# A change to a kernel

A Trainium2 kernel in raw Bass. Each change is traced through the code before it is run; then its result is given, and at the end why.

## The inputs

The reference program's inputs, by name, type and shape:

~~~text
x: float32 [8, 512, 256]
ctx_1024: float32 [8, 512, 256]
L0_attn_Wk: float32 [128, 256]
L0_attn_bk: float32 [128]
L0_attn_Wv: float32 [128, 256]
L0_attn_bv: float32 [128]
L0_attn_Wq: float32 [128, 256]
L0_attn_bq: float32 [128]
L0_attn_Wo: float32 [256, 128]
L0_attn_bo: float32 [256]
L0_xattn_w_q: float32 [256, 256]
L0_xattn_b_q: float32 [256]
L0_xattn_w_k: float32 [256, 256]
L0_xattn_b_k: float32 [256]
L0_xattn_w_v: float32 [256, 256]
L0_xattn_b_v: float32 [256]
L0_xattn_w_o: float32 [256, 256]
L0_xattn_b_o: float32 [256]
L0_ffn_W_qkv: float32 [256, 768]
L0_ffn_b_qkv: float32 [768]
L0_ffn_W_gate: float32 [256, 8]
L0_ffn_b_gate: float32 [8]
L0_ffn_W_experts: float32 [8, 256, 256]
L0_ffn_b_experts: float32 [8, 256]
~~~

## The kernel

This version passes the check below. Parts that the changes do not touch are left out, as marked.

~~~python
from contextlib import ExitStack
import concourse.bass as bass
from concourse import mybir
F32 = mybir.dt.float32
I32 = mybir.dt.int32
F32R = mybir.dt.float32r
ALU = mybir.AluOpType
ACT = mybir.ActivationFunctionType
AX_X = mybir.AxisListType.X
P = 128
B, T, D = 8, 512, 256
DC = D // P
TB = T // P
MEM = 128
H, HD = 16, 16
G, HG = 4, 4
E = 8
TERMS = 3
ROWS = TERMS * HD
VW = HD + 4
SHIFT = 2
SIDES = 2
PAIRS = H // SIDES
HALF = PAIRS // DC
RING = 3
Q_PART = (0, 0, 1)
K_PART = (0, 1, 0)
EPS = 1e-5
DECAY, RATE = 0.99, 0.01
A_AT = [0, 512, 896, 1152]
PHASES = [("C", 0)] + [ph for n in range(B - 1) for ph in (("C", n + 1), ("S", n))] + [("S", B - 1)]
PHASE = {ph: p for p, ph in enumerate(PHASES)}
SLOTS = G * TB
MAX_LEAD = 6
GROUPS = G * len(PHASES)
LIN_FIRST = {"q1": (-23, 0), "k1": (-23, 1), "v1": (-22, 0), "s0": (-22, 1), "s1": (-21, 0), "s23": (-21, 1),
             "o1": (-20, 0), "y01": (-19, 0), "y23": (-19, 1), "kc0": (-18, 0), "cv0": (-18, 0), "x0": (-17, 1),
             "x1": (-16, 0), "cv1": (-16, 1), "qc0": (-15, 0), "kc1": (-15, 1), "qc1": (-14, 0),
             "stats01": (-19, 1), "stats23": (-18, 0), "aggr": (-18, 0), "root": (-18, 0), "apply01": (-18, 0),
             "apply23": (-18, 0),
             "x_bias": (-21, 0), "x1_bias": (-17, 0), "load_xT": (-21, 1), "load_x": (-16, 0), "load_ctx": (-13, 0)}
LIN_SECOND = {"q1": (-6, 1), "k1": (-5, 1), "v1": (-4, 1), "s0": (-3, 0), "s1": (-2, 0), "s23": (-1, 0),
              "o1": (0, 1), "y01": (1, 0), "y23": (2, 0), "kc0": (2, 1), "x0": (5, 0), "x1": (5, 0), "qc0": (6, 1),
              "cv0": (7, 1), "cv1": (8, 1), "kc1": (10, 1), "qc1": (11, 1),
              "stats01": (2, 0), "stats23": (3, 0), "aggr": (3, 0), "root": (3, 1), "apply01": (4, 0), "apply23": (4, 1),
              "x_bias": (-4, 0), "x1_bias": (24, 0), "load_xT": (-3, 0), "load_x": (5, 0), "load_ctx": (13, 0)}
LIN = {"q1": (-36, 1), "k1": (-35, 1), "v1": (-34, 1), "s0": (-27, 0), "s1": (-25, 0), "s23": (-24, 0),
       "o1": (-23, 1), "y01": (-21, 0), "y23": (-20, 0), "x0": (-17, 0), "x1": (-16, 0), "kc0": (-14, 1),
       "qc0": (-13, 1), "cv0": (-9, 1), "cv1": (-8, 1), "kc1": (-6, 1), "qc1": (-5, 1),
       "stats01": (-20, 0), "stats23": (-19, 0), "aggr": (-19, 1), "root": (-18, 0), "apply01": (-18, 1),
       "apply23": (-17, 0),
       "x_bias": (-27, 0), "x1_bias": (7, 0), "load_xT": (-33, 0), "load_x": (-17, 1), "load_ctx": (-1, 0)}
MID_LONG = {"hT0": (19, 0), "hT1": (20, 0), "cy0": (21, 1), "cy1": (22, 1), "x2T0": (27, 0), "x2T1": (28, 0),
            "gate": (29, 0), "combT": (32, 0), "be0": (33, 0), "be1": (36, 0), "k3c0": (34, 1), "q3c0": (35, 1),
            "v3a": (38, 1), "v3b": (39, 1), "k3c1": (42, 1), "q3c1": (43, 1),
            "stats01": (22, 1), "stats23": (23, 1), "aggr": (24, 0), "root": (24, 1), "apply01": (25, 1),
            "apply23": (26, 0), "g_exp": (30, 0), "choose": (30, 1)}
MID_SHORT = {"hT0": (19, 0), "hT1": (19, 1), "cy0": (20, 1), "cy1": (20, 1), "x2T0": (22, 1), "x2T1": (22, 1),
             "k3c0": (23, 0), "q3c0": (23, 1), "gate": (24, 0), "k3c1": (27, 1), "q3c1": (28, 1), "v3a": (29, 1),
             "v3b": (31, 1), "combT": (32, 0), "be0": (33, 0), "be1": (36, 0),
             "stats01": (21, 0), "stats23": (21, 0), "aggr": (21, 0), "root": (21, 1), "apply01": (22, 0),
             "apply23": (22, 0), "g_exp": (25, 0), "choose": (25, 0)}
LAST = {"sum": (3, 0), "stats01": (4, 0), "stats23": (4, 1), "aggr": (5, 0), "root": (5, 1), "apply01": (7, 0),
        "apply23": (8, 0), "out": (9, 0)}
MOE_LONG = [(s, 1) for s in (31, 32, 33, 36, 37, 40, 44, 45, 46, 47, 48, 49, 52)] + [(55, 0), (56, 0), (57, 1)]
MOE_FIRST = [(25, 1), (26, 1), (27, 0), (28, 0), (29, 0), (30, 1), (31, 0), (32, 1), (33, 0), (33, 1), (36, 1), (37, 0),
             (39, 0), (40, 0), (41, 0), (41, 1)]
MOE_LAST_BUT_ONE = [(s, 1) for s in (31, 32, 33, 36, 37, 40, 41)] + [(44, 0)] + \
                   [(s, 1) for s in (44, 45, 46, 47, 48, 49, 50, 51)]
MOE_LAST = [(s, 1) for s in (25, 26, 30)] + [(s, 1) for s in range(32, 45)]
MOE_ENTRIES = TB * E // 2 + 2
UNITS_LIN = ("q1", "k1", "v1", "s0", "s1", "s23", "o1", "y01", "y23", "x0", "x1", "kc0", "qc0", "cv0", "cv1", "kc1", "qc1")
UNITS_MID = ("hT0", "hT1", "cy0", "cy1", "x2T0", "x2T1", "k3c0", "q3c0", "gate", "k3c1", "q3c1", "v3a", "v3b",
             "combT", "be0", "be1")
FIRST_HALF, LAST_HALF = 2 * -23, 2 * (SLOTS * len(PHASES) + 10)
def start_of(kind, n):
    return SLOTS * PHASE[kind, n]
def lin_table(n):
    return LIN_FIRST if n == 0 else LIN_SECOND if n == 1 else LIN
def lin_at(task, n):
    slot, half = lin_table(n)[task]
    return 2 * (slot + (start_of("C", n) if n >= 2 else 0)) + half
def mid_at(task, n):
    slot, half = (MID_SHORT if n in (0, B - 1) else MID_LONG)[task]
    return 2 * (slot + start_of("C", n)) + half
def last_at(task, n):
    slot, half = LAST[task]
    return 2 * (slot + start_of("S", n) + SLOTS) + half
def moe_at(n, k):
    table = MOE_FIRST if n == 0 else MOE_LAST if n == B - 1 else MOE_LAST_BUT_ONE if n == B - 2 else MOE_LONG
    slot, half = table[k]
    return 2 * (slot + start_of("C", n)) + half
def plan_units():
    halves = {t: [] for t in range(FIRST_HALF, LAST_HALF + 1)}
    for g in range(GROUPS):
        halves[2 * (4 * g - 2)].append(("shift", g))
    for g in range(GROUPS):
        halves[2 * (4 * g + 6)].append(("heads", g))
    for n in range(B):
        for k in range(TB * E // 2):
            halves[moe_at(n, k)].append((f"moe{k}", n))
    for n in range(B):
        for task in UNITS_MID:
            halves[mid_at(task, n)].append((task, n))
    for n in range(B):
        for task in UNITS_LIN:
            halves[lin_at(task, n)].append((task, n))
    assert max(len(units) for units in halves.values()) <= 2
    return halves
UNITS = plan_units()
ORDER = [unit for t in sorted(UNITS) for unit in UNITS[t]]
PLACE = {unit: u for u, unit in enumerate(ORDER)}
SPLITS = ("kc0", "kc1", "qc0", "qc1", "k3c0", "k3c1", "q3c0", "q3c1")
def own_signal(task):
    return task in SPLITS or task in ("be0", "be1", "shift", "heads", "gate") or task.startswith("moe")
TAKEN = {unit: sum(not own_signal(ORDER[v][0]) for v in range(u % 2, u + 1, 2)) for u, unit in enumerate(ORDER)}
ENTRY = {}
for unit in ORDER:
    if unit[0].startswith("moe") or unit[0] in ("be0", "be1"):
        ENTRY[unit] = MOE_ENTRIES * unit[1] + sum(1 for other in ENTRY if other[1] == unit[1])
def plan_others():
    halves = {e: {t: [] for t in range(FIRST_HALF, LAST_HALF + 1)} for e in ("dve", "pool", "act", "sp")}
    for n in range(B):
        for task in ("stats01", "stats23", "aggr"):
            halves["dve"][lin_at(task, n)].append((task, 0, n))
            halves["dve"][mid_at(task, n)].append((task, 1, n))
            halves["dve"][last_at(task, n)].append((task, 2, n))
        halves["pool"][lin_at("root", n)].append(("root", 0, n))
        halves["pool"][mid_at("root", n)].append(("root", 1, n))
        for task in ("sum", "root", "apply01", "apply23"):
            halves["pool"][last_at(task, n)].append((task, 2, n))
        for task in ("apply01", "apply23"):
            halves["act"][lin_at(task, n)].append((task, 0, n))
            halves["act"][mid_at(task, n)].append((task, 1, n))
        halves["dve"][mid_at("choose", n)].append(("choose", 1, n))
        halves["act"][mid_at("g_exp", n)].append(("g_exp", 1, n))
        halves["pool"][lin_at("x_bias", n)].append(("x_bias", 0, n))
        halves["pool"][lin_at("x1_bias", n)].append(("x1_bias", 1, n))
        for c in range(DC):
            halves["pool"][mid_at(f"x2T{c}", n) + 2].append((f"x2_low{c}", 1, n))
        if n + 1 < B:
            for task in ("load_xT", "load_x", "load_ctx"):
                halves["sp"][lin_at(task, n)].append((task, n + 1))
        halves["sp"][last_at("out", n)].append(("out", n))
        for c in range(DC):
            for layer, at, names in (("C", lin_at, ("kc", "qc")), ("S", mid_at, ("k3c", "q3c"))):
                for kind, name in zip("kq", names):
                    halves["sp"][at(f"{name}{c}", n) + 1].append(("stack_" + kind, 2 * PHASE[layer, n] + c))
    for (task, n), k in ENTRY.items():
        t = mid_at(task, n) if task in ("be0", "be1") else moe_at(n, int(task[3:]))
        halves["pool"][t + 1].append((task, 1, n))
    for g in range(GROUPS):
        halves["act"][2 * (4 * g + 4) + 1].append(("oT", g, None))
        halves["sp"][2 * (4 * g - 2) + 1].insert(0, ("shift", g))
    return halves
OTHERS = plan_others()
EARLY = ("wq1", "wk1", "wv1", "bq1", "bk1", "bv1", "decay", "wo1", "bo1", "ident")
def head_tile(i):
    g, n = i // (HG * TB), i % (HG * TB)
    return g, n // (TB * SIDES), n // SIDES % TB, n % SIDES
def decoder(nc, x, xT, ctxT, w, out):
    with ExitStack() as ctx:
        def sb(name, shape, dt=F32):
            return ctx.enter_context(nc.sbuf_tensor(name, shape, dt))
        def sem(name):
            return ctx.enter_context(nc.semaphore(name))
        W = {name: sb("w_" + name, list(ap.shape)) for name, ap in w.items() if name != "we"}
        ident = W["ident"]
# ... lines 169 to 177 left out
        v1 = lin[:, 1280:1280 + TB * MEM].rearrange("p (n m) -> p n m", n=TB)
# ... lines 179 to 181 left out
        x1 = sb("x1", [P, TB, D])
        x1b = sb("x1b", [P, TB, D])
        x2 = sb("x2", [P, 2, TB, D])
# ... lines 185 to 188 left out
        ks = sb("ks", [P, RING, HALF, T])
        v2 = [sb(f"v2_{n}", [P, TB, H * VW + 32 - VW]) for n in range(2)]
        probs = sb("probs", [P, 3, SIDES, T])
        oT = sb("oT", [P, T])
        heads = sb("heads", [P, TB, D])
# ... lines 194 to 198 left out
        mv = sb("mv", [P, 3, TB, 2])
        var = sb("var", [P, 3, TB])
        rstd = sb("rstd", [P, 3, TB])
        less = sb("less", [P, 2, TB])
        drop = sb("drop", [P, 2, TB])
        power = sb("power", [P, TB])
# ... lines 205 to 215 left out
        we_stage = (probs[:].rearrange("p s h t -> p (s h t)")[:, 0:E * D],
                    x2[:].rearrange("p k n d -> p (k n d)"))
        sc = ctx.enter_context(nc.psum_tensor("sc", [P, SIDES, 512], F32))
        mx = ctx.enter_context(nc.psum_tensor("mx", [P, 3, 512], F32))
        ms = ctx.enter_context(nc.psum_tensor("ms", [P, 2, 512], F32))
        op = ctx.enter_context(nc.psum_tensor("op", [P, 512], F32))
        w_in, w_late, we_in = sem("w_in"), sem("w_late"), sem("we_in")
        scaled, we_cut, fills = sem("scaled"), sem("we_cut"), sem("fills")
        x_in, xT_in, ctx_in, y_out = sem("x_in"), sem("xT_in"), sem("ctx_in"), sem("y_out")
        stack_in = {"k": sem("stack_k_in"), "q": sem("stack_q_in")}
        shift_in = [sem(f"shift_in{n}") for n in range(2)]
        ms_t = [sem(f"ms_t{n}") for n in range(2)]
        ms_out = [sem(f"ms_out{n}") for n in range(2)]
# ... lines 229 to 233 left out
        rs, heads_out = sem("rs"), sem("heads_out")
        res_out = [sem(f"res_out{k}") for k in range(3)]
        ln_step = [sem(f"ln_step{k}") for k in range(3)]
        ln_out = [sem(f"ln_out{k}") for k in range(3)]
        xb_out, x1b_out, x2_low = sem("xb_out"), sem("x1b_out"), sem("x2_low")
        g_step, g_exp = sem("g_step"), sem("g_exp")
        moe_out, acc = sem("moe_out"), sem("acc")
        LN_STEPS = (12, 12, 10)
        G_STEPS = 12
        LATE = tuple(n for n in w if n not in EARLY and n != "we")
        block = ctx.enter_context(nc.Block())
        def unit_bank(unit):
            return ms[:, PLACE[unit] % 2, :]
        def wait_unit(eng, *unit):
            eng.wait_ge(ms_t[PLACE[unit] % 2], PLACE[unit] // 2 + 1)
        def wait_unit_out(eng, task, n):
# ... lines 250 to 255 left out
            elif task == "heads":
                eng.wait_ge(heads_out, n + 1)
            elif task == "gate":
                eng.wait_ge(g_step, G_STEPS * n + 1)
            else:
                eng.wait_ge(ms_out[PLACE[task, n] % 2], TAKEN[task, n])
        def half_stack(task, n):
            return 2 * PHASE["S" if "3" in task else "C", n] + int(task[-1])
        def stack_of(g):
            return 2 * (g // G) + g % G // 2
        @block.sync
        def _(sp):
            def load(name, n):
                if name == "load_xT":
                    if n >= 1:
                        wait_unit(sp, "v1", n - 1)
                    sp.dma_start(xT_s[:], xT[n:n + 1].rearrange("o (c p) t -> p (o c) t", p=P)).then_inc(xT_in, 16)
                elif name == "load_x":
                    if n >= 1:
                        sp.wait_ge(ln_out[0], TB * n)
                    sp.dma_start(x_s[:], x[n:n + 1].rearrange("o (n p) d -> p (o n) d", p=P)).then_inc(x_in, 16)
                else:
                    if n >= 1:
                        wait_unit(sp, "kc1", n - 1)
                        wait_unit(sp, "cv1", n - 1)
                    sp.dma_start(ctxT_s[:], ctxT[n:n + 1].rearrange("o (c p) t -> p (o c) t", p=P)).then_inc(ctx_in, 16)
            def stack(name, e):
                dst, which = (ks, K_PART) if name == "k" else (qs, Q_PART)
                sp.wait_ge(part_low[name], e + 1)
                if e >= RING:
                    sp.wait_ge(score, 2 * 8 * (e - RING + 1))
                    sp.wait_ge(max_t, 32 * (e - RING + 1))
                for side in range(SIDES):
                    for r in range(TERMS):
                        at = 64 * side + HD * r
                        sp.dma_start(dst[at:at + HD, e % RING, :, :],
                                     part[name][64 * side:64 * side + 64, which[r], :]).then_inc(stack_in[name], 16)
            def shift(g):
                sp.wait_ge(shift_out, g + 1)
                wide = HG // SIDES
                first = wide * (g % 2)
                for side in range(SIDES):
                    at = 64 * side + ROWS
                    rows = SHIFT * wide * TB
                    sp.dma_start(qs[at:at + SHIFT, stack_of(g) % RING, first:first + wide, :]
                                 .rearrange("a h (n t) -> a (h n) t", n=TB),
                                 shift_r[rows * side:rows * side + rows, g % 2, :]).then_inc(shift_in[g % 2], 16)
            def output(n):
                sp.wait_ge(ln_out[2], TB * (n + 1))
                sp.dma_start(out[n:n + 1].rearrange("o (n p) d -> p (o n) d", p=P), x2[:, n % 2, :, :]).then_inc(y_out, 16)
            sp.dma_start(W["wq1"][:], w["wq1"]).then_inc(w_in, 16)
            load("load_xT", 0)
            sp.dma_start(W["wk1"][:], w["wk1"]).then_inc(w_in, 16)
            load("load_x", 0)
            load("load_ctx", 0)
            for name in LATE:
                sp.dma_start(W[name][:], w[name]).then_inc(w_late, 16)
            for c in range(DC):
                sp.dma_start(we_stage[c], w["we"][:, c, :]).then_inc(we_in, 16)
            for t in range(FIRST_HALF, LAST_HALF + 1):
                for task, n in OTHERS["sp"][t]:
                    if task == "shift":
                        shift(n)
                    elif task in ("stack_k", "stack_q"):
                        stack(task[-1], n)
                    elif task == "out":
                        output(n)
                    else:
                        load(task, n)
            sp.wait_ge(y_out, 16 * B)
        @block.tensor
        def _(pe):
            def mm(dst, lhsT, rhs, first, last):
                return nc.tensor.matmul(dst, lhsT, rhs, start=first, stop=last, skip_group_check=True)
            def project(dst, wt, src, cols):
                for c in range(DC):
                    last = mm(dst, wt[:, c, cols], src[:, c, :], c == 0, c == DC - 1)
                return last
            def project_rows(bank, width, src, wt, cols, blocks):
                for j, t in enumerate(blocks):
                    for c in range(DC):
                        last = mm(bank[:, j * width:(j + 1) * width], src[:, c, t * P:(t + 1) * P], wt[:, c, cols],
                                  c == 0, c == DC - 1)
                return last
            def transpose_rows(bank, src, c):
                for t in range(TB):
                    last = nc.tensor.transpose(bank[:, t * P:(t + 1) * P], src[:, t, c * P:(c + 1) * P], ident[:])
                return last
            def unit(task, n):
# ... lines 345 to 354 left out
                elif task in ("s0", "s1", "s23"):
                    wait_unit_out(pe, "q1", n)
                    wait_unit_out(pe, "k1", n)
                    at = 0
                    for i in map(int, task[1:]):
# ... lines 360 to 442 left out
            def max_tiles(i):
                g, pair, t, _ = head_tile(i)
                e = stack_of(g)
                if i % 32 == 0:
                    for name in "kq":
                        pe.wait_ge(stack_in[name], 16 * TERMS * SIDES * (e + 1))
                if i >= 2:
                    pe.wait_ge(max_out, i - 1)
                for side in range(SIDES):
                    at = 64 * side
                    mm(mx[:, (i + side) % 3, :], qs[at:at + ROWS, e % RING, 2 * (g % 2) + pair, t * P:t * P + P].bitcast(F32R),
                       ks[at:at + ROWS, e % RING, 2 * (g % 2) + pair, :].bitcast(F32R), True, True).then_inc(max_t, 1)
            def scores(s, h):
                g, kb = s // TB, s % TB
# ... lines 457 to 459 left out
                if kb == 0 and h == 0:
                    pe.wait_ge(shift_in[g % 2], 16 * SIDES * (g // 2 + 1))
                for side in range(SIDES):
                    at = 64 * side
# ... lines 464 to 467 left out
            def values(s):
                g, kb = s // TB, s % TB
                p = g // G
                pe.wait_ge(exp_out, 2 * s + 2)
                if s % SLOTS == 0:
                    layer, n = PHASES[p]
                    for name in ("cv0", "cv1") if layer == "C" else ("v3a", "v3b"):
                        wait_unit_out(pe, name, n)
                if kb == 0 and g >= 1:
                    pe.wait_ge(oT_out, g)
                for j in range(HG):
                    at = (HG * (g % G) + j) * VW
                    last = mm(op[32 * j:32 * j + 32, :], v2[p % 2][:, kb, at:at + 32],
                              probs[:, (2 * s + j // 2) % 3, j % 2, :], kb == 0, kb == TB - 1)
                last.then_inc(pv, 1)
            pe.wait_ge(w_in, 16 * len(EARLY))
            for t in range(FIRST_HALF, LAST_HALF + 1):
                s, h = t // 2, t % 2
                if t == lin_at("kc0", 0):
                    pe.wait_ge(w_late, 16 * len(LATE))
                    pe.wait_ge(scaled, 4)
                if 0 <= s < SLOTS * len(PHASES):
                    scores(s, h)
                if 0 <= s + MAX_LEAD < SLOTS * len(PHASES):
                    max_tiles(4 * (s + MAX_LEAD) + 2 * h)
                if h == 0 and 1 <= s <= SLOTS * len(PHASES):
                    if s == 1:
                        pe.wait_ge(fills, 3)
                    values(s - 1)
                if h == 1:
                    for task, n in UNITS[t - 1] + UNITS[t]:
                        unit(task, n)
        @block.scalar
        def _(act):
            def copy(dst, src, bias=None):
                if bias is None:
                    return nc.scalar.activation(dst, src, ACT.Copy)
                return nc.scalar.activation(dst, src, ACT.Identity, bias=bias, scale=1.0)
            def high(task, n):
                name, c = task[0], int(task[-1])
                e = half_stack(task, n)
                bias = {"kc": W["bk2"], "qc": bq2, "k3": W["bk3"], "q3": bq3}[task[0:2]]
                if e >= 1:
                    act.wait_ge(stack_in[name], 16 * TERMS * SIDES * e)
                wait_unit(act, task, n)
                copy(part[name][:, 0, :].bitcast(F32R), unit_bank((task, n)), bias[:, c:c + 1]).then_inc(part_high[name], 1)
            def take_out(task, n):
                bank = unit_bank((task, n))
                done = ms_out[PLACE[task, n] % 2]
                if task in ("q1", "k1"):
                    if n >= 1:
                        wait_unit(act, "qc1", n - 1)
                    wait_unit(act, task, n)
                    copy(q1T if task == "q1" else k1T, bank, W["b" + task][:, 0:1]).then_inc(done, 1)
                elif task == "o1":
                    wait_unit(act, task, n)
# ... lines 524 to 544 left out
                elif task.startswith("moe"):
# ... lines 546 to 549 left out
                    if k >= 2:
                        act.wait_ge(acc, 2 * (k - 1))
                    for j in range(2):
                        e = 2 * pair + j
                        nc.scalar.activation(moe[:, k % 2, j * D:j * D + D], bank[:, j * D:j * D + D], ACT.Copy,
                                             scale=comb[:, t, e:e + 1]).then_inc(moe_out, 1)
            def exps(s, h):
                act.wait_ge(score, 2 * s + h + 1)
                if s - 1 + h >= 1:
                    act.wait_ge(pv, s - 1 + h)
                nc.scalar.activation(probs[:, (2 * s + h) % 3, :, :], sc[:], ACT.Exp).then_inc(exp_out, 1)
            def other(task, k, n):
                if task == "oT":
                    act.wait_ge(pv, TB * (k + 1))
                    if k >= 1:
                        wait_unit(act, "heads", k - 1)
                    copy(oT[:], op[:]).then_inc(oT_out, 1)
                elif task in ("apply01", "apply23"):
# ... lines 568 to 572 left out
                    if k == 1 and n >= 2:
                        act.wait_ge(y_out, 16 * (n - 1))
                    act.wait_ge(ln_step[k], LN_STEPS[k] * (n + 1))
                    for t in (0, 1) if task == "apply01" else (2, 3):
                        nc.scalar.activation(dst[:, t, :], src[:, t, :], ACT.Identity, bias=drop[:, k, t:t + 1],
                                             scale=rstd[:, k, t:t + 1]).then_inc(ln_out[k], 1)
                else:
                    act.wait_ge(g_step, G_STEPS * n + 3)
                    nc.scalar.activation(g_e[:], g_l[:], ACT.Exp).then_inc(g_exp, 1)
            for name in EARLY:
                if name not in ("wq1", "wk1"):
                    act.dma_start(W[name][:], w[name]).then_inc(w_in, 16)
            act.wait_ge(w_in, 16 * len(EARLY))
            for t in range(FIRST_HALF, LAST_HALF + 1):
                s, h = t // 2, t % 2
                if t == lin_at("y01", 0):
                    act.wait_ge(w_late, 16 * len(LATE))
                    nc.scalar.mul(bq2[:], W["bq2"][:], HD ** -0.5).then_inc(scaled, 1)
                    nc.scalar.mul(bq3[:], W["bq3"][:], HD ** -0.5).then_inc(scaled, 1)
# ... lines 592 to 594 left out
                if t == 2 * -12:
                    act.wait_ge(we_in, 16 * DC)
                    for c in range(DC):
                        copy(we_part[0][:, c, :].bitcast(F32R), we_stage[c]).then_inc(we_cut, 1)
# ... lines 599 to 610 left out
        def _(dve):
            def low(task, n):
                name, c = task[0], int(task[-1])
                e = half_stack(task, n)
                bias = {"kc": W["bk2"], "qc": bq2, "k3": W["bk3"], "q3": bq3}[task[0:2]]
                dve.wait_ge(part_high[name], e + 1)
                nc.vector.scalar_tensor_tensor(out=part[name][:, 1, :].bitcast(F32R), in0=unit_bank((task, n)),
                                               scalar=bias[:, c:c + 1], in1=part[name][:, 0, :], op0=ALU.add,
                                               op1=ALU.subtract).then_inc(part_low[name], 1)
            def values_in(dst, task, n, h, bias):
                return nc.vector.tensor_tensor(
                    dst[:, 2 * h:2 * h + 2, 0:H * VW].rearrange("p n (h d) -> p n h d", h=H)[:, :, :, 0:HD],
                    unit_bank((task, n)).rearrange("p (n h d) -> p n h d", n=2, h=H),
                    bias[:].rearrange("p (o h d) -> p o h d", o=1, h=H).broadcast_to([P, 2, H, HD]), ALU.add)
# ... lines 625 to 690 left out
            def max_tile(i):
# ... lines 692 to 694 left out
                dve.wait_ge(max_t, i + 1)
                nc.vector.tensor_reduce(maxes[:, g % 2, at:at + 1], mx[:, i % 3, :], AX_X, ALU.max).then_inc(max_out, 1)
                if i % size == size - 1:
                    m = maxes[:, g % 2, :].rearrange("p (s m) -> p s m", s=SIDES)
# ... lines 699 to 704 left out
                    nc.vector.scalar_tensor_tensor(out=shift_n[:, g % 2, :, 1, :].bitcast(F32R), in0=m, scalar=-1.0,
                                                   in1=shift_n[:, g % 2, :, 0, :], op0=ALU.mult,
                                                   op1=ALU.subtract).then_inc(shift_cut, 1)
            def norm(task, k, n):
                src = (x_s, x1b, x2[:, n % 2])[k]
                step, base = ln_step[k], LN_STEPS[k] * n
                if task in ("stats01", "stats23"):
                    h = int(task == "stats23")
                    if k == 0:
                        wait_unit_out(dve, ("y01", "y23")[h], n)
                    elif k == 1:
                        wait_unit_out(dve, ("cy0", "cy1")[h], n)
                    else:
                        dve.wait_ge(res_out[2], 2 * n + h + 1)
                    for t in (2 * h, 2 * h + 1):
                        nc.vector.bn_stats(stats[:, k, t, :], src[:, t, :]).then_inc(step, 1)
                else:
                    dve.wait_ge(step, base + TB)
                    for t in range(TB):
                        nc.vector.bn_aggr(mv[:, k, t, :], stats[:, k, t, :]).then_inc(step, 1)
            def choose(n):
                def g_wait(k):
                    dve.wait_ge(g_step, G_STEPS * n + k)
                wide = [P, TB, E]
                dve.wait_ge(g_exp, n + 1)
                nc.vector.tensor_reduce(g_s[:, 0, :], g_e[:], AX_X, ALU.add).then_inc(g_step, 1)
                g_wait(4)
                nc.vector.reciprocal(g_s[:, 1, :], g_s[:, 0, :]).then_inc(g_step, 1)
                g_wait(5)
                nc.vector.tensor_tensor(g_p[:], g_e[:],
                                        g_s[:, 1, :].rearrange("p (n o) -> p n o", o=1).broadcast_to(wide),
                                        ALU.mult).then_inc(g_step, 1)
                g_wait(6)
                mine = g_p[:].rearrange("p n (e o) -> p n e o", o=1).broadcast_to([P, TB, E, E])
                theirs = g_p[:].rearrange("p n (o e) -> p n o e", o=1).broadcast_to([P, TB, E, E])
                nc.vector.tensor_tensor(above[:], theirs, mine, ALU.is_gt).then_inc(g_step, 1)
                nc.vector.tensor_tensor(tied[:], theirs, mine, ALU.is_equal).then_inc(g_step, 1)
                g_wait(8)
                earlier = W["earlier"][:].rearrange("p (o m) -> p o m", o=1).broadcast_to([P, TB, E * E])
                nc.vector.tensor_tensor(tied[:].rearrange("p n e m -> p n (e m)"),
                                        tied[:].rearrange("p n e m -> p n (e m)"), earlier, ALU.mult) \
                    .then_inc(g_step, 1)
                g_wait(9)
                nc.vector.tensor_tensor(above[:], above[:], tied[:], ALU.add).then_inc(g_step, 1)
                g_wait(10)
                nc.vector.tensor_reduce(rank[:], above[:], AX_X, ALU.add).then_inc(g_step, 1)
                g_wait(11)
                if n >= 1:
                    dve.wait_ge(moe_out, 2 * MOE_ENTRIES * n)
                nc.vector.scalar_tensor_tensor(out=comb[:], in0=rank[:], scalar=2.0, in1=g_p[:],
                                               op0=ALU.is_lt, op1=ALU.mult).then_inc(g_step, 1)
            for n in range(2):
                nc.vector.memset(v2[n][:], 1.0).then_inc(fills, 1)
            nc.vector.memset(power[:], -0.5).then_inc(fills, 1)
            for side in range(SIDES):
                nc.vector.memset(ks[64 * side + 32:64 * side + 64, :, :, :], 1.0).then_inc(fills, 1)
            dve.wait_ge(w_in, 16 * len(EARLY))
            dve.wait_ge(fills, 5)
            for t in range(FIRST_HALF, LAST_HALF + 1):
                s, h = t // 2, t % 2
                if t == lin_at("kc0", 0) + 1:
                    dve.wait_ge(w_late, 16 * len(LATE))
                if 0 <= s + MAX_LEAD < SLOTS * len(PHASES):
                    for side in range(SIDES):
                        max_tile(4 * (s + MAX_LEAD) + 2 * h + side)
                for task, n in UNITS.get(t - 1, []):
                    take_out(task, n)
                for task, k, n in OTHERS["dve"][t]:
                    if task == "choose":
                        choose(n)
                    else:
                        norm(task, k, n)
        @block.gpsimd
        def _(pool):
            def norm(task, k, n):
                step, base = ln_step[k], LN_STEPS[k] * n
                if task == "sum":
                    pool.wait_ge(acc, 2 * MOE_ENTRIES * (n + 1))
                    pool.wait_ge(heads_out, G * (PHASE["S", n] + 1))
                    for h in range(2):
                        nc.gpsimd.tensor_tensor(x2[:, n % 2, 2 * h:2 * h + 2, :], heads[:, 2 * h:2 * h + 2, :],
                                                x2[:, n % 2, 2 * h:2 * h + 2, :], ALU.add).then_inc(res_out[2], 1)
                elif task == "root":
                    pool.wait_ge(step, base + 8)
                    nc.gpsimd.tensor_scalar(var[:, k, :], mv[:, k, :, 1], EPS, None, ALU.add).then_inc(step, 1)
                    pool.wait_ge(step, base + 9)
                    nc.gpsimd.tensor_tensor(rstd[:, k, :], var[:, k, :], power[:], ALU.pow).then_inc(step, 1)
                    pool.wait_ge(step, base + 10)
                    if k < 2:
                        nc.gpsimd.tensor_scalar(less[:, k, :], mv[:, k, :, 0], -1.0, None, ALU.mult).then_inc(step, 1)
                        pool.wait_ge(step, base + 11)
                        nc.gpsimd.tensor_tensor(drop[:, k, :], less[:, k, :], rstd[:, k, :], ALU.mult).then_inc(step, 1)
                else:
                    pool.wait_ge(step, base + LN_STEPS[k])
                    for t in (0, 1) if task == "apply01" else (2, 3):
                        nc.gpsimd.tensor_scalar(x2[:, n % 2, t, :], x2[:, n % 2, t, :], mv[:, 2, t, 0:1], rstd[:, 2, t:t + 1],
                                                ALU.subtract, ALU.mult).then_inc(ln_out[2], 1)
            def other(task, n):
                if task == "x_bias":
                    pool.wait_ge(x_in, 16 * (n + 1))
                    nc.gpsimd.tensor_tensor(x_s[:], x_s[:],
                                            W["bo1"][:].rearrange("p (o d) -> p o d", o=1).broadcast_to([P, TB, D]),
                                            ALU.add).then_inc(xb_out, 1)
                elif task == "x1_bias":
                    pool.wait_ge(ln_out[0], TB * (n + 1))
                    if n >= 1:
                        pool.wait_ge(ln_out[1], TB * n)
                    nc.gpsimd.tensor_tensor(x1b[:], x1[:],
                                            W["bo2"][:].rearrange("p (o d) -> p o d", o=1).broadcast_to([P, TB, D]),
                                            ALU.add).then_inc(x1b_out, 1)
                elif task in ("x2_low0", "x2_low1"):
                    c = int(task[-1])
                    wait_unit_out(pool, f"x2T{c}", n)
                    nc.gpsimd.tensor_tensor(x2T_part[1][:, c, :].bitcast(F32R), x2T[:, c, :], x2T_part[0][:, c, :],
                                            ALU.subtract).then_inc(x2_low, 1)
                elif task in ("be0", "be1"):
                    k, h = ENTRY[task, n], int(task[2])
                    pool.wait_ge(moe_out, 2 * k + 2)
                    if k >= 1:
                        pool.wait_ge(acc, 2 * k)
                    nc.gpsimd.tensor_tensor(x2[:, n % 2, 2 * h:2 * h + 2, :], x2[:, n % 2, 2 * h:2 * h + 2, :],
                                            moe[:, k % 2, :].rearrange("p (n d) -> p n d", n=2), ALU.add).then_inc(acc, 2)
                else:
                    k, t = ENTRY[task, n], int(task[3:]) // (E // 2)
                    for j in range(2):
                        pool.wait_ge(moe_out, 2 * k + j + 1)
                        if k + j >= 1:
                            pool.wait_ge(acc, 2 * k + j)
                        nc.gpsimd.tensor_tensor(x2[:, n % 2, t, :], x2[:, n % 2, t, :], moe[:, k % 2, j * D:j * D + D],
                                                ALU.add).then_inc(acc, 1)
            pool.wait_ge(w_in, 16 * len(EARLY))
            pool.wait_ge(fills, 5)
            for t in range(FIRST_HALF, LAST_HALF + 1):
                if t == lin_at("x1_bias", 0):
                    pool.wait_ge(w_late, 16 * len(LATE))
                if t == 2 * -12:
                    for c in range(DC):
                        pool.wait_ge(we_cut, DC + c)
                        nc.gpsimd.tensor_tensor(we_part[1][:, c, :].bitcast(F32R), we_stage[c], we_part[0][:, c, :],
                                                ALU.subtract).then_inc(we_cut, 1)
                for task, k, n in OTHERS["pool"][t]:
                    if task in ("sum", "root", "apply01", "apply23"):
# ... lines 847 to 849 left out
def by_chunk(a):
    return a.reshape(DC, P, -1).transpose(1, 0, 2)
def head_rows(a):
    return a.reshape(DC, H // DC // SIDES, SIDES, HD, -1).transpose(0, 2, 3, 1, 4).reshape(D, -1)
def kernel(**inputs):
# ... lines 855 to 857 left out
    def arr(name):
        return np.asarray(inputs[name])
    def rows(a):
        return np.broadcast_to(a.reshape(1, -1), (P, a.size))
# ... lines 862 to 887 left out
    ap = {n: nc.dram_tensor(n, a.shape, F32, kind="ExternalInput").ap() for n, a in arrays.items()}
    out = nc.dram_tensor("out_0", x.shape, F32, kind="ExternalOutput").ap()
# ... lines 890 to 893 left out
~~~

## The check

Each version is built for the chip and then run in the instruction-level simulator with its race detector on. The run must end, and the outputs must be finite and agree with the reference within bounds. A version can fail by a data race, a semaphore race, a deadlock, NaN or inf, wrong values, a read of memory that it has not written, or a refusal by the build. The simulator fills memory that was never written with NaN and refuses most reads of bytes that still belong to an earlier tile.

## Change 1, to the kernel above

~~~diff
--- before.py
+++ after.py
@@ -35,15 +35,17 @@
 GROUPS = G * len(PHASES)
 LIN_FIRST = {"q1": (-23, 0), "k1": (-23, 1), "v1": (-22, 0), "s0": (-22, 1), "s1": (-21, 0), "s23": (-21, 1),
              "o1": (-20, 0), "y01": (-19, 0), "y23": (-19, 1), "kc0": (-18, 0), "cv0": (-18, 0), "x0": (-17, 1),
-             "x1": (-16, 0), "cv1": (-16, 1), "qc0": (-15, 0), "kc1": (-15, 1), "qc1": (-14, 0),
+             "x1": (-16, 0), "qc0": (-15, 0), "cv1": (-15, 1), "kc1": (-14, 0), "qc1": (-14, 1),
              "stats01": (-19, 1), "stats23": (-18, 0), "aggr": (-18, 0), "root": (-18, 0), "apply01": (-18, 0),
              "apply23": (-18, 0),
-             "x_bias": (-21, 0), "x1_bias": (-17, 0), "load_xT": (-21, 1), "load_x": (-16, 0), "load_ctx": (-13, 0)}
-LIN_SECOND = {"q1": (-6, 1), "k1": (-5, 1), "v1": (-4, 1), "s0": (-3, 0), "s1": (-2, 0), "s23": (-1, 0),
-              "o1": (0, 1), "y01": (1, 0), "y23": (2, 0), "kc0": (2, 1), "x0": (5, 0), "x1": (5, 0), "qc0": (6, 1),
-              "cv0": (7, 1), "cv1": (8, 1), "kc1": (10, 1), "qc1": (11, 1),
-              "stats01": (2, 0), "stats23": (3, 0), "aggr": (3, 0), "root": (3, 1), "apply01": (4, 0), "apply23": (4, 1),
-              "x_bias": (-4, 0), "x1_bias": (24, 0), "load_xT": (-3, 0), "load_x": (5, 0), "load_ctx": (13, 0)}
+             "x_bias": (-21, 0), "x1_bias": (-17, 0), "load_xT": (-21, 1), "load_x": (-13, 1), "load_ctx": (-12, 0)}
+LIN_SECOND = {"q1": (-13, 0), "k1": (-13, 1), "v1": (-12, 0), "s0": (-6, 1), "s1": (-5, 1), "s23": (-4, 1),
+              "o1": (-3, 1), "y01": (-1, 1), "y23": (0, 1), "kc0": (2, 1), "x0": (4, 0), "x1": (5, 0), "qc0": (6, 1),
+              "cv0": (5, 1), "cv1": (7, 1), "kc1": (9, 1), "qc1": (10, 1),
+              "stats01": (0, 0), "stats23": (1, 0), "aggr": (1, 0), "root": (1, 1), "apply01": (2, 0), "apply23": (2, 1),
+              "x_bias": (-4, 0), "x1_bias": (24, 0), "load_xT": (-11, 0), "load_x": (3, 0), "load_ctx": (12, 0)}
+LIN_THIRD = {"q1": (-37, 1), "k1": (-36, 1), "v1": (-35, 1), "s0": (-33, 0), "s1": (-32, 0), "s23": (-31, 0),
+             "o1": (-31, 1)}
 LIN = {"q1": (-36, 1), "k1": (-35, 1), "v1": (-34, 1), "s0": (-27, 0), "s1": (-25, 0), "s23": (-24, 0),
        "o1": (-23, 1), "y01": (-21, 0), "y23": (-20, 0), "x0": (-17, 0), "x1": (-16, 0), "kc0": (-14, 1),
        "qc0": (-13, 1), "cv0": (-9, 1), "cv1": (-8, 1), "kc1": (-6, 1), "qc1": (-5, 1),
@@ -55,7 +57,7 @@
             "v3a": (38, 1), "v3b": (39, 1), "k3c1": (42, 1), "q3c1": (43, 1),
             "stats01": (22, 1), "stats23": (23, 1), "aggr": (24, 0), "root": (24, 1), "apply01": (25, 1),
             "apply23": (26, 0), "g_exp": (30, 0), "choose": (30, 1)}
-MID_SHORT = {"hT0": (19, 0), "hT1": (19, 1), "cy0": (20, 1), "cy1": (20, 1), "x2T0": (22, 1), "x2T1": (22, 1),
+MID_SHORT = {"hT0": (19, 0), "hT1": (19, 1), "cy0": (20, 1), "cy1": (20, 1), "x2T0": (22, 0), "x2T1": (22, 1),
              "k3c0": (23, 0), "q3c0": (23, 1), "gate": (24, 0), "k3c1": (27, 1), "q3c1": (28, 1), "v3a": (29, 1),
              "v3b": (31, 1), "combT": (32, 0), "be0": (33, 0), "be1": (36, 0),
              "stats01": (21, 0), "stats23": (21, 0), "aggr": (21, 0), "root": (21, 1), "apply01": (22, 0),
@@ -76,7 +78,7 @@
 def start_of(kind, n):
     return SLOTS * PHASE[kind, n]
 def lin_table(n):
-    return LIN_FIRST if n == 0 else LIN_SECOND if n == 1 else LIN
+    return LIN_FIRST if n == 0 else LIN_SECOND if n == 1 else {**LIN, **LIN_THIRD} if n == 2 else LIN
 def lin_at(task, n):
     slot, half = lin_table(n)[task]
     return 2 * (slot + (start_of("C", n) if n >= 2 else 0)) + half
@@ -94,8 +96,6 @@
     halves = {t: [] for t in range(FIRST_HALF, LAST_HALF + 1)}
     for g in range(GROUPS):
         halves[2 * (4 * g - 2)].append(("shift", g))
-    for g in range(GROUPS):
-        halves[2 * (4 * g + 6)].append(("heads", g))
     for n in range(B):
         for k in range(TB * E // 2):
             halves[moe_at(n, k)].append((f"moe{k}", n))
@@ -105,6 +105,8 @@
     for n in range(B):
         for task in UNITS_LIN:
             halves[lin_at(task, n)].append((task, n))
+    for g in range(GROUPS):
+        halves[2 * (4 * g + 6) + 1].append(("heads", g))
     assert max(len(units) for units in halves.values()) <= 2
     return halves
 UNITS = plan_units()
@@ -121,17 +123,18 @@
 def plan_others():
     halves = {e: {t: [] for t in range(FIRST_HALF, LAST_HALF + 1)} for e in ("dve", "pool", "act", "sp")}
     for n in range(B):
+        halves["pool"][lin_at("root", n)].append(("root", 0, n))
+        halves["pool"][mid_at("root", n)].append(("root", 1, n))
+        halves["pool"][last_at("root", n)].append(("root", 2, n))
+        for task in ("sum", "apply01", "apply23"):
+            halves["pool" if n + 1 < B else "dve"][last_at(task, n)].append((task, 2, n))
+        for task in ("apply01", "apply23"):
+            halves["act"][lin_at(task, n)].append((task, 0, n))
+            halves["act"][mid_at(task, n)].append((task, 1, n))
         for task in ("stats01", "stats23", "aggr"):
             halves["dve"][lin_at(task, n)].append((task, 0, n))
             halves["dve"][mid_at(task, n)].append((task, 1, n))
             halves["dve"][last_at(task, n)].append((task, 2, n))
-        halves["pool"][lin_at("root", n)].append(("root", 0, n))
-        halves["pool"][mid_at("root", n)].append(("root", 1, n))
-        for task in ("sum", "root", "apply01", "apply23"):
-            halves["pool"][last_at(task, n)].append((task, 2, n))
-        for task in ("apply01", "apply23"):
-            halves["act"][lin_at(task, n)].append((task, 0, n))
-            halves["act"][mid_at(task, n)].append((task, 1, n))
         halves["dve"][mid_at("choose", n)].append(("choose", 1, n))
         halves["act"][mid_at("g_exp", n)].append(("g_exp", 1, n))
         halves["pool"][lin_at("x_bias", n)].append(("x_bias", 0, n))
@@ -154,7 +157,8 @@
         halves["sp"][2 * (4 * g - 2) + 1].insert(0, ("shift", g))
     return halves
 OTHERS = plan_others()
-EARLY = ("wq1", "wk1", "wv1", "bq1", "bk1", "bv1", "decay", "wo1", "bo1", "ident")
+FIRST = ("wq1", "wk1", "bq1", "bk1")
+EARLY = ("wv1", "bv1", "decay", "wo1", "bo1", "ident")
 def head_tile(i):
     g, n = i // (HG * TB), i % (HG * TB)
     return g, n // (TB * SIDES), n // SIDES % TB, n % SIDES
@@ -219,7 +223,7 @@
         mx = ctx.enter_context(nc.psum_tensor("mx", [P, 3, 512], F32))
         ms = ctx.enter_context(nc.psum_tensor("ms", [P, 2, 512], F32))
         op = ctx.enter_context(nc.psum_tensor("op", [P, 512], F32))
-        w_in, w_late, we_in = sem("w_in"), sem("w_late"), sem("we_in")
+        w_first, w_in, w_late, we_in = sem("w_first"), sem("w_in"), sem("w_late"), sem("we_in")
         scaled, we_cut, fills = sem("scaled"), sem("we_cut"), sem("fills")
         x_in, xT_in, ctx_in, y_out = sem("x_in"), sem("xT_in"), sem("ctx_in"), sem("y_out")
         stack_in = {"k": sem("stack_k_in"), "q": sem("stack_q_in")}
@@ -240,7 +244,7 @@
         moe_out, acc = sem("moe_out"), sem("acc")
         LN_STEPS = (12, 12, 10)
         G_STEPS = 12
-        LATE = tuple(n for n in w if n not in EARLY and n != "we")
+        LATE = tuple(n for n in w if n not in FIRST + EARLY and n != "we")
         block = ctx.enter_context(nc.Block())
         def unit_bank(unit):
             return ms[:, PLACE[unit] % 2, :]
@@ -282,6 +286,8 @@
             def stack(name, e):
                 dst, which = (ks, K_PART) if name == "k" else (qs, Q_PART)
                 sp.wait_ge(part_low[name], e + 1)
+                if e == 0:
+                    sp.wait_ge(fills, 5)
                 if e >= RING:
                     sp.wait_ge(score, 2 * 8 * (e - RING + 1))
                     sp.wait_ge(max_t, 32 * (e - RING + 1))
@@ -301,11 +307,18 @@
                                  .rearrange("a h (n t) -> a (h n) t", n=TB),
                                  shift_r[rows * side:rows * side + rows, g % 2, :]).then_inc(shift_in[g % 2], 16)
             def output(n):
-                sp.wait_ge(ln_out[2], TB * (n + 1))
-                sp.dma_start(out[n:n + 1].rearrange("o (n p) d -> p (o n) d", p=P), x2[:, n % 2, :, :]).then_inc(y_out, 16)
-            sp.dma_start(W["wq1"][:], w["wq1"]).then_inc(w_in, 16)
+                if n + 1 < B:
+                    sp.wait_ge(ln_out[2], TB * (n + 1))
+                    sp.dma_start(out[n:n + 1].rearrange("o (n p) d -> p (o n) d", p=P), x2[:, n % 2, :, :]).then_inc(y_out, 16)
+                else:
+                    for h in range(2):
+                        sp.wait_ge(ln_out[2], TB * n + 2 * h + 2)
+                        sp.dma_start(out[n:n + 1, 2 * h * P:2 * h * P + 2 * P].rearrange("o (n p) d -> p (o n) d", p=P),
+                                     x2[:, n % 2, 2 * h:2 * h + 2, :]).then_inc(y_out, 16)
+            sp.dma_start(W["wq1"][:], w["wq1"]).then_inc(w_first, 16)
             load("load_xT", 0)
-            sp.dma_start(W["wk1"][:], w["wk1"]).then_inc(w_in, 16)
+            sp.dma_start(W["wk1"][:], w["wk1"]).then_inc(w_first, 16)
+            sp.dma_start(W["decay"][:], w["decay"]).then_inc(w_in, 16)
             load("load_x", 0)
             load("load_ctx", 0)
             for name in LATE:
@@ -322,7 +335,7 @@
                         output(n)
                     else:
                         load(task, n)
-            sp.wait_ge(y_out, 16 * B)
+            sp.wait_ge(y_out, 16 * (B + 1))
         @block.tensor
         def _(pe):
             def mm(dst, lhsT, rhs, first, last):
@@ -480,9 +493,11 @@
                     last = mm(op[32 * j:32 * j + 32, :], v2[p % 2][:, kb, at:at + 32],
                               probs[:, (2 * s + j // 2) % 3, j % 2, :], kb == 0, kb == TB - 1)
                 last.then_inc(pv, 1)
-            pe.wait_ge(w_in, 16 * len(EARLY))
+            pe.wait_ge(w_first, 16 * len(FIRST))
             for t in range(FIRST_HALF, LAST_HALF + 1):
                 s, h = t // 2, t % 2
+                if t == lin_at("v1", 0):
+                    pe.wait_ge(w_in, 16 * len(EARLY))
                 if t == lin_at("kc0", 0):
                     pe.wait_ge(w_late, 16 * len(LATE))
                     pe.wait_ge(scaled, 4)
@@ -492,7 +507,7 @@
                     max_tiles(4 * (s + MAX_LEAD) + 2 * h)
                 if h == 0 and 1 <= s <= SLOTS * len(PHASES):
                     if s == 1:
-                        pe.wait_ge(fills, 3)
+                        pe.wait_ge(fills, 5)
                     values(s - 1)
                 if h == 1:
                     for task, n in UNITS[t - 1] + UNITS[t]:
@@ -579,10 +594,12 @@
                 else:
                     act.wait_ge(g_step, G_STEPS * n + 3)
                     nc.scalar.activation(g_e[:], g_l[:], ACT.Exp).then_inc(g_exp, 1)
+            for name in ("bq1", "bk1"):
+                act.dma_start(W[name][:], w[name]).then_inc(w_first, 16)
             for name in EARLY:
-                if name not in ("wq1", "wk1"):
+                if name != "decay":
                     act.dma_start(W[name][:], w[name]).then_inc(w_in, 16)
-            act.wait_ge(w_in, 16 * len(EARLY))
+            act.wait_ge(w_first, 16 * len(FIRST))
             for t in range(FIRST_HALF, LAST_HALF + 1):
                 s, h = t // 2, t % 2
                 if t == lin_at("y01", 0):
@@ -722,6 +739,18 @@
                     dve.wait_ge(step, base + TB)
                     for t in range(TB):
                         nc.vector.bn_aggr(mv[:, k, t, :], stats[:, k, t, :]).then_inc(step, 1)
+            def last_norm(task, n):
+                if task == "sum":
+                    dve.wait_ge(acc, 2 * MOE_ENTRIES * (n + 1))
+                    dve.wait_ge(heads_out, G * (PHASE["S", n] + 1))
+                    for h in range(2):
+                        nc.vector.tensor_tensor(x2[:, n % 2, 2 * h:2 * h + 2, :], heads[:, 2 * h:2 * h + 2, :],
+                                                x2[:, n % 2, 2 * h:2 * h + 2, :], ALU.add).then_inc(res_out[2], 1)
+                else:
+                    dve.wait_ge(ln_step[2], LN_STEPS[2] * (n + 1))
+                    for t in (0, 1) if task == "apply01" else (2, 3):
+                        nc.vector.tensor_scalar(x2[:, n % 2, t, :], x2[:, n % 2, t, :], mv[:, 2, t, 0:1], rstd[:, 2, t:t + 1],
+                                                ALU.subtract, ALU.mult).then_inc(ln_out[2], 1)
             def choose(n):
                 def g_wait(k):
                     dve.wait_ge(g_step, G_STEPS * n + k)
@@ -753,9 +782,6 @@
                     dve.wait_ge(moe_out, 2 * MOE_ENTRIES * n)
                 nc.vector.scalar_tensor_tensor(out=comb[:], in0=rank[:], scalar=2.0, in1=g_p[:],
                                                op0=ALU.is_lt, op1=ALU.mult).then_inc(g_step, 1)
-            for n in range(2):
-                nc.vector.memset(v2[n][:], 1.0).then_inc(fills, 1)
-            nc.vector.memset(power[:], -0.5).then_inc(fills, 1)
             for side in range(SIDES):
                 nc.vector.memset(ks[64 * side + 32:64 * side + 64, :, :, :], 1.0).then_inc(fills, 1)
             dve.wait_ge(w_in, 16 * len(EARLY))
@@ -772,6 +798,8 @@
                 for task, k, n in OTHERS["dve"][t]:
                     if task == "choose":
                         choose(n)
+                    elif task in ("sum", "apply01", "apply23"):
+                        last_norm(task, n)
                     else:
                         norm(task, k, n)
         @block.gpsimd
@@ -832,6 +860,9 @@
                             pool.wait_ge(acc, 2 * k + j)
                         nc.gpsimd.tensor_tensor(x2[:, n % 2, t, :], x2[:, n % 2, t, :], moe[:, k % 2, j * D:j * D + D],
                                                 ALU.add).then_inc(acc, 1)
+            nc.gpsimd.memset(power[:], -0.5).then_inc(fills, 1)
+            for n in range(2):
+                nc.gpsimd.memset(v2[n][:], 1.0).then_inc(fills, 1)
             pool.wait_ge(w_in, 16 * len(EARLY))
             pool.wait_ge(fills, 5)
             for t in range(FIRST_HALF, LAST_HALF + 1):
~~~

### Trace

1. The diff, hunk by hunk.
- Tables: `LIN_FIRST`, `LIN_SECOND` and `MID_SHORT["x2T0"]` get new halves. `LIN_THIRD` is new, for n = 2. Touches unit order, `ms` banks, `ms_t`, `ms_out`, `TAKEN`.
- `plan_units`: `heads` moves from half `2*(4g+6)` to `2*(4g+6)+1` and is appended last.
- `plan_others`: for n = 7, `sum`, `apply01` and `apply23` go to DVE; list order changes.
- `FIRST`/`EARLY`, `w_first`, `LATE`: the weight semaphore is split.
- SP: `fills` wait in `stack`; the last output in two halves on `y_out`; `decay` on SP.
- PE: waits `w_first`, then `w_in` at `v1`; `fills` 3 becomes 5.
- ACT: DMA list; first wait is now `w_first`.
- DVE: `last_norm` added; `v2` and `power` memsets removed. Pool: those memsets added.

2. Occupancy against `assert max(...) <= 2`. Shifts sit at (4g-2, 0), heads at (4g+6, 1).
- Prologue: (-18,0) holds kc0 and cv0. Then cv1 (-15,1), kc1 (-14,0), qc1 (-14,1), next q1 of n=1 at (-13,0).
- n=1: (6,1) holds qc0 and heads 0; (10,1) holds qc1 and heads 1.
- n=2, start 48: q1 11,1; k1 12,1; v1 13,1; s0 15,0; s1 16,0; s23 17,0; o1 17,1; y01 27,0 with moe2; y23 28,0 with moe3; x0 31,0 with moe6; x1 32,0 with combT; kc0 34,1 with heads.
- n=0 mid: (22,0) holds shift 6 and x2T0; (22,1) holds x2T1 and heads 4; (26,1) and (30,1) hold a moe and heads.
- Middle: (38,1) cy1 of n=1 and heads; (50,1) k3c0 and heads; (62,1) moe8 and heads; (46,1) v1 of n=3 and heads.
- End: (222,1) and (226,1) moe of n=6 and heads; (227,1) moe and hT1 of n=7; (230,0) shift and x2T0; (230,1) x2T1 and heads; (234,1), (238,1), (242,1), (246,1), (250,1) moe and heads.
No half reaches three.

3. Does the new order mix banks? `PLACE`, `TAKEN` and `ENTRY` are recomputed from `ORDER`. PE runs `UNITS[t - 1] + UNITS[t]` at h = 1, which is `ORDER`; DVE walks the same lists through `UNITS.get(t - 1, [])`. Bank parity and counts follow the list.

4. Is q1 of n=1 or n=2 too early for the buffer it overwrites? `take_out` waits `wait_unit(act, "qc1", n - 1)`. n=1: qc1(0) is at (-14,1), q1 at (-13,0). n=2: qc1(1) at (10,1), q1 at (11,1). The wait names an earlier PE unit both times. v1, the s units and o1 follow the previous batch's y23 in PE order, and TensorE matmuls complete in program order by the Trainium skill's TensorE page. For n=2 o1 now ends at 17,1 while y01 waits until 27,0, with hT and cy of n=0 between. Whether o1's buffer shares bytes with those is in left-out lines; nothing printed shows a share.

5. SP order, to find a blocking load. Prologue: load_xT(1) at (-21,1) waits v1(0). The stacks run at (-18,1), (-15,1), (-14,1), (-13,0); then load_x(1) (-13,1) waits `ln_out[0]` >= 4, from applies at (-18,0); load_ctx(1) (-12,0) waits kc1(0) and cv1(0); load_xT(2) (-11,0) waits v1(1) at (-12,0). At (3,0) load_x(2) precedes stack_k e=2 and waits `ln_out[0]` >= 8, ACT's apply23 at (2,1). That ACT point needs scores of slots 0 to 2, hence stacks 0 and 1 and shift 0, all issued earlier. Stack 2 is first wanted by `max_tiles` i=64 at slot 10. No cycle.

6. `LIN_SECOND` norms: y01 at (-1,1) is taken by t=(0,0) on DVE's rule; stats01 is at (0,0), and the loop does `take_out` before `OTHERS["dve"][t]`. y23 (0,1), stats23 and aggr (1,0) likewise. root (1,1), apply (2,0) and (2,1), x0 (4,0) follow.

7. x2T0 at (22,0) shares its half with apply01/apply23 of n=0 on ACT. Does ACT take x2T0 before the applies that feed it? ACT's loop and x2T0's taker are left out. PE issues x2T0 at (22,1), as before. The old `LIN` already pairs x0 (-17,0) with apply23 (-17,0), which does not settle ACT's order for x2T0. The question stays open, with no printed line showing a fault. Pool's low part moves to (23,0) and still calls `wait_unit_out`.

8. Weights. `w_first`: wq1, wk1 on SP and bq1, bk1 on ACT, 4 x 16 = 64, the waited total. `w_in`: decay on SP and wv1, bv1, wo1, bo1, ident on ACT, 96, the waited total. A full-total wait cannot pass early. PE runs q1 and k1 at t=-45, then waits `w_in` at t=-44, before v1 and s0 at t=-43. ACT's printed early reads are `W["b" + task]` for q1 and k1, covered by `w_first`. DVE and Pool still wait `w_in`. ACT's o1 comes behind `wait_unit`, so behind PE's `w_in` wait.

9. `fills` now has two writers: Pool 3, DVE 2. Printed waits are all for 5: SP, PE, DVE, Pool. PE's wait for 3 was changed to 5. Both engines memset before waiting, so no cycle. `power` has its Pool reader and `v2` its DVE writers after 5. The Pool memsets are SBUF fp32, which GpSimd may write.

10. `last_norm`, n=7. `sum` is at slot 240+19 = 259, half 0. The last heads, g=63, is at (258,1), and DVE handles that unit's list at t=(259,0) before its others. So `heads_out` >= 64 is not awaited ahead of its own take-out. `acc` >= 2*18*8 = 288 is Pool's last entry, planned by slot 253. `res_out[2]` becomes 15 and 16; Pool's 14 were seen by DVE's stats of n=6, so no mix. stats (4,0), (4,1), aggr (5,0), Pool root (5,1), apply (7,0): `ln_step[2]` 70+4+4+2 = 80 = 10*8. The operands are fp32 SBUF from partition 0, and the two pointer scalars share a dtype.

11. `ln_out[2]` then has two writers: can DVE's 29 to 32 arrive before Pool's 25 to 28? DVE waits 80, which needs Pool's root(7), issued at slot 261 after Pool's apply(6) at slots 247 and 248. The Trainium skill's GPSIMD page says cores do not bar each other between instructions, yet each core keeps its own FIFO. Completion needs all eight cores, so root(7) cannot complete before apply23(6). SP's 30 and 32 match DVE's two pairs.

12. `y_out`: seven outputs of 16 and two halves, 144 = 16*(8+1). ACT's `16 * (n - 1)` is at most 96, and out(6) needs S6 exps that stand after ACT's apply of n=7 (slot 230), so it cannot fill that count. The slice 256h to 256h+256 matches tiles 2h and 2h+1.

13. Weighing. Counts, occupancy and moved waits close. The riskiest new access is DVE's in-place apply on `x2` with SP's half output; `dve.wait_ge(ln_step[2], LN_STEPS[2] * (n + 1))` and `sp.wait_ge(ln_out[2], TB * n + 2 * h + 2)` close it. What remains is in left-out lines: ACT's order at (22,0), and a possible buffer share of o1 for n=2. A pass is forecast.

Verdict before the run: it passes the check (chance of passing: 77 in 100).

### Result

The version passed the check. It also gave the right result on a Trainium2 chip.

## Why change 1 passed

A near version failed with a data race:

~~~text
RaceCondition: Serialization hazard (Pool instruction with Q7 core 0 writing SBUF partitions 96-111 then Pool instruction with Q7 core 6 writing SBUF partitions 96-111): the earlier instruction is Pool instruction #5 and engine Pool is only synchronized with Pool instructions through #4 when the current instruction issues; two Q7 cores both reading, or both writing, the same 16 SBUF partitions at the same time can corrupt data and hang the Pool engine (seen on trn2 hardware). Make the Pool engine wait for the earlier instruction's completion before it issues the current one.
Earlier instruction:
[cut]
~~~

From that version to this one:

~~~diff
--- before.py
+++ after.py
@@ -783,5 +783,6 @@
                 nc.vector.scalar_tensor_tensor(out=comb[:], in0=rank[:], scalar=2.0, in1=g_p[:],
                                                op0=ALU.is_lt, op1=ALU.mult).then_inc(g_step, 1)
-            nc.vector.memset(ks[32:64, :, :, :], 1.0).then_inc(fills, 1)
+            for side in range(SIDES):
+                nc.vector.memset(ks[64 * side + 32:64 * side + 64, :, :, :], 1.0).then_inc(fills, 1)
             dve.wait_ge(w_in, 16 * len(EARLY))
             dve.wait_ge(fills, 5)
@@ -860,5 +861,4 @@
                         nc.gpsimd.tensor_tensor(x2[:, n % 2, t, :], x2[:, n % 2, t, :], moe[:, k % 2, j * D:j * D + D],
                                                 ALU.add).then_inc(acc, 1)
-            nc.gpsimd.memset(ks[96:128, :, :, :], 1.0).then_inc(fills, 1)
             nc.gpsimd.memset(power[:], -0.5).then_inc(fills, 1)
             for n in range(2):
~~~

The risky place is the new Pool preamble: `nc.gpsimd.memset(power[:], -0.5)` and then two memsets of `v2[n][:]`, with no Pool wait between them. All three operands start at partition 0, so each Q7 core writes the same 16 partitions every time, and its own order suffices.

The near version put `nc.gpsimd.memset(ks[96:128, :, :, :], 1.0)` first. Counted from start partition 96, core 0 writes partitions 96 to 111 there. In the memset of `power`, which starts at 0, core 6 writes those partitions. The message names exactly these cores and partitions, with Pool unsynchronized between its instructions; the `ks` and `power` memsets are the likely pair.

The passing version leaves both `ks` halves on DVE: `nc.vector.memset(ks[64 * side + 32:64 * side + 64, :, :, :], 1.0)`. In the kernel before the change all fills were on DVE, which kept this hazard away.

The rule comes from the message. The Trainium skill's GPSIMD page supports the missing ordering: consecutive Pool instructions are no barrier between Q7 cores. The count of `fills` still holds: three Pool and two DVE increments meet the printed waits for 5.

The trace in hindsight. The forecast was right. Step 9 touched the deciding place but closed it with "The Pool memsets are SBUF fp32, which GpSimd may write" and the count 3 + 2 = 5. It did not test the operands' start partitions, which is what keeps the added neighbours safe; step 11 used the per-core order only for `ln_out[2]`. Step 13 named the `x2` apply as the riskiest access, not this one. Recounted figures include 288 for `acc`, 80 for `ln_step[2]`, 144 for `y_out` and slots 247, 248 and 261. Steps 4 and 7 left doubts on left-out lines (a buffer share of o1, ACT's order for x2T0). The pass shows no fault from either in this check.

To carry over. When fills move to Pool, compare the start partitions of neighbouring Pool instructions: with different starts, different Q7 cores can write the same 16 partitions, and then a wait on the earlier instruction's completion or an explicit drain is needed between them.
